# A change to a kernel

A Trainium2 kernel in raw Bass. Each change is traced through the code before it is run; then its result is given, and at the end why.

## The inputs

From the reference program:

~~~python
kernel_name = 'mk_flamingo_gated_d2_seqx_r8_cc2f31'
~~~

The reference program's inputs, by name, type and shape:

~~~text
x: float32 [4, 256, 256]
ctx_512: float32 [4, 256, 64]
g_xattn: float32 [2]
g_ffn: float32 [2]
L0_xattn_Wq: float32 [64, 64]
L0_xattn_Wk: float32 [64, 64]
L0_xattn_gamma_raw: float32 []
L0_ffn_gate_weight: float32 [8, 256]
L0_ffn_gate_up_weights: float32 [8, 352, 256]
L0_ffn_down_weights: float32 [8, 256, 176]
L0_ffn_shared_gate_up: float32 [704, 256]
L0_ffn_shared_down: float32 [256, 352]
L1_xattn_Wq: float32 [2048, 256]
L1_xattn_w_kc_q: float32 [16, 128, 192]
L1_xattn_w_kc_kv: float32 [16, 128, 64]
L1_xattn_W_qr: float32 [16, 192, 64]
L1_xattn_W_kr: float32 [16, 64, 64]
L1_xattn_Wo: float32 [256, 2048]
L1_ffn_gate_w: float32 [256, 16]
L1_ffn_expert_bias: float32 [16]
L1_ffn_shared_gate_w: float32 [256, 128]
L1_ffn_shared_up_w: float32 [256, 128]
L1_ffn_shared_down_w: float32 [128, 256]
L1_ffn_experts_gate_up: float32 [16, 256, 256]
L1_ffn_experts_down: float32 [16, 128, 256]
~~~

## The kernel

This version passes the check below. Parts that the changes do not touch are left out, as marked.

~~~python
from contextlib import ExitStack
import numpy as np
import concourse.bass as bass
from concourse import mybir
F32 = mybir.dt.float32
F32R = mybir.dt.float32r
U32 = mybir.dt.uint32
I32 = mybir.dt.int32
BF16 = mybir.dt.bfloat16
ALU = mybir.AluOpType
ACT = mybir.ActivationFunctionType
AX_X = mybir.AxisListType.X
P = 128
B, S, D = 4, 256, 256
T = B * S
NT = T // P
KD = D // P
# ... lines 18 to 23 left out
NSH = (FS0 + P - 1) // P
N0 = R0 + NSH
# ... lines 26 to 36 left out
H, KH, CQ, R = 16, 128, 192, 64
NPAIR = H // 2
# ... lines 39 to 42 left out
GOFF = KD * 2 * CQ
# ... lines 44 to 46 left out
def build(nc, a, out):
    with ExitStack() as ctx:
# ... lines 49 to 185 left out
        folds = nc.dram_tensor("folds", (NPAIR, P, FW), F32, kind="Internal").ap()
        class Seq:
            def __init__(self, eng, name):
                self.eng, self.sem, self.n = eng, sem(name), 0
# ... lines 190 to 192 left out
            def wait(self):
                self.eng.wait_ge(self.sem, self.n)
# ... lines 195 to 211 left out
        s_f, s_fcp = sems("folds", "done", "parts_copied")
# ... lines 213 to 235 left out
        class Norm:
            def __init__(self, sems_of, i, hf, banks):
                self.i, self.hf, self.banks = i, hf, banks
                self.var, self.root, self.ln, self.tr, self.h, self.l = sems_of
                self.tiles = slice(4 * hf, 4 * hf + 4)
            def stats(self, seq):
# ... lines 242 to 248 left out
                nc.vector.tensor_scalar(var[:, self.tiles], mv[:, self.tiles, 1], EPS, None,
                                        ALU.add).then_inc(self.var, 1)
            def act_root(self, act):
                act.wait_ge(self.var, self.i + 1)
                nc.scalar.activation(root[:, self.tiles], var[:, self.tiles], ACT.Sqrt).then_inc(self.root, 1)
            def scale(self, dve, seq):
# ... lines 255 to 270 left out
            def pe_transpose(self, pe):
# ... lines 272 to 280 left out
            def act_high(self, act):
                for g in range(2):
                    b, h, _ = self.views(g)
                    act.wait_ge(self.tr, 2 * self.i + g + 1)
                    nc.scalar.activation(h, b, ACT.Copy).then_inc(self.h, 1)
            def low(self, dve):
                for g in range(2):
                    b, h, lo = self.views(g)
                    dve.wait_ge(self.h, 2 * self.i + g + 1)
                    nc.vector.tensor_tensor(lo, b, h, ALU.subtract).then_inc(self.l, 1)
            def pe_whole(self, pe):
                pe.wait_ge(self.l, 2 * self.i + 2)
# ... lines 293 to 295 left out
        n_ffn0 = [Norm(later_norm, hf, hf, ((5, 6), (6, 7))[hf]) for hf in range(2)]
        n_att = [Norm(later_norm, 2 + hf, hf, (6, 7)) for hf in range(2)]
        n_ffn1 = [Norm(later_norm, 4 + hf, hf, (0, 1) if hf == 0 else (6, 7)) for hf in range(2)]
# ... lines 299 to 301 left out
        class Router:
            def __init__(self, layer, hf, norm, tbank, lbank, cbank=None):
                self.layer, self.hf, self.norm, self.tbank, self.lbank, self.cbank = layer, hf, norm, tbank, lbank, cbank
                self.ne = (E0, E1)[layer]
                self.lT, self.lTc, self.logit, self.act, self.shift, self.comb, self.cT, self.cTc, self.row, self.rowc = route_sems[layer]
                self.ts = slice(4 * hf, 4 * hf + 4)
                self.lg = bank[lbank][:, 0:4 * self.ne].rearrange("p (t e) -> p t e", e=self.ne)
            def pe_logits(self, pe):
# ... lines 310 to 317 left out
            def act_logits(self, act):
                act.wait_ge(self.lT, self.hf + 1)
                nc.scalar.activation(lgT[0:self.ne, :], bank[self.tbank][0:self.ne, :],
                                     ACT.Copy).then_inc(self.lTc, 1)
            def pe_turn_logits(self, pe):
                pe.wait_ge(self.lTc, self.hf + 1)
                ne = self.ne
                for t in range(4):
                    last = nc.tensor.matmul(bank[self.lbank][:, t * ne:(t + 1) * ne], lgT[0:ne, t * P:(t + 1) * P],
                                            ident[0:ne, 0:ne], start=True, stop=True, is_transpose=True)
                last.then_inc(self.logit, 1)
# ... lines 329 to 346 left out
        def route0_shift(r, dve, seq):
            ts = r.ts
            dve.wait_ge(r.logit, r.hf + 1)
            seq.link(nc.vector.tensor_reduce(rmax[:, ts], r.lg, AX_X, ALU.max))
            nc.vector.tensor_tensor(sel[:, ts, 0:E0], r.lg, wide(rmax[:, ts], E0), ALU.subtract).then_inc(r.shift, 1)
        def route0_choose(r, dve, seq):
# ... lines 353 to 363 left out
        def comb_pe(r, pe):
            pe.wait_ge(r.comb, r.hf + 1)
            for j in range(4):
                last = nc.tensor.matmul(bank[r.cbank][0:E0, j * P:(j + 1) * P], comb[:, 4 * r.hf + j, 0:E0], ident[:],
                                        start=True, stop=True, is_transpose=True)
            last.then_inc(r.cT, 1)
# ... lines 370 to 383 left out
        def choose1(r, dve, seq):
# ... lines 385 to 401 left out
            nc.vector.tensor_tensor(chosen[:, ts, :], ohs[:, ts, 0, :], ohs[:, ts, 1, :],
                                    ALU.add).then_inc(s_chosen, 1)
# ... lines 404 to 491 left out
        def rows_of(dve, seq):
# ... lines 493 to 497 left out
            nc.vector.tensor_tensor(rows_u[:], rows_f[:], past[:], ALU.add).then_inc(s_row_of, 1)
# ... lines 499 to 508 left out
        route = [[Router(0, 0, n_ffn0[0], 5, 6, 7), Router(0, 1, n_ffn0[1], 7, 6, 7)],
                 [Router(1, 0, n_ffn1[0], 1, 2), Router(1, 1, n_ffn1[1], 7, 6)]]
        class Ffn:
            def __init__(self, layer, n, loops):
# ... lines 513 to 521 left out
            def run(self, eng, body, hooks):
                for c in range(2 * self.n - 1):
                    first, count = self.loops[c // self.n]
                    at = c % self.n - first
# ... lines 526 to 534 left out
            def load_gateup(self, sp, st):
                sp.dma_start(raw[st.b][:, 0:GU], self.weights[st.e][:, 0:GU]).then_inc(self.raw_g[st.b], 16)
            def load_down(self, sp, st):
                sp.dma_start(raw[st.b][:, GU:WC], self.weights[st.e][:, GU:WC]).then_inc(self.raw_d[st.b], 16)
# ... lines 539 to 552 left out
            def split_gateup(self, act, st):
                act.wait_ge(self.raw_g[st.b], st.loads * 16)
                nc.scalar.activation(wt_h[st.b][:, 0:GU], raw[st.b][:, 0:GU], ACT.Copy).then_inc(self.wgh, 1)
            def split_down(self, act, st):
                act.wait_ge(self.raw_d[st.b], st.loads * 16)
# ... lines 558 to 561 left out
            def act_high(self, act, st):
                act.wait_ge(self.hid, st.k + 1)
                nc.scalar.activation(hid_h[st.b][:], hid[st.b][:], ACT.Copy).then_inc(self.hh, 1)
# ... lines 565 to 580 left out
            def low(self, eng, vec, st):
                eng.wait_ge(self.hh, st.k + 1)
                vec.tensor_tensor(hid_l[st.b][:], hid[st.b][:], hid_h[st.b][:],
                                        ALU.subtract).then_inc(self.hl, 1)
            def add(self, dve, st):
                dve.wait_ge(self.down, st.k + 1)
                for t in range(4):
                    last = nc.vector.scalar_tensor_tensor(
                        out=x[:, 4 * st.hf + t, :], in0=bank[4 + t // 2][:, (t % 2) * D:(t % 2 + 1) * D],
                        scalar=tg[:, 3:4], in1=x[:, 4 * st.hf + t, :], op0=ALU.mult, op1=ALU.add)
                last.then_inc(self.acc, 1)
# ... lines 592 to 598 left out
            def gateup(self, pe, st):
                for wp, xps in ((wt_h, (xT_h, xT_l)), (wt_l, (xT_h,))):
                    pe.wait_ge(self.wgh if wp is wt_h else self.wgl, st.k + 1)
# ... lines 602 to 616 left out
            def pe_down(self, pe, st):
# ... lines 618 to 620 left out
                for hp, wps in ((hid_h, (wt_h, wt_l)), (hid_l, (wt_h,))):
                    pe.wait_ge(self.hh if hp is hid_h else self.hl, st.k + 1)
# ... lines 623 to 630 left out
            def prog_sp(self, sp, hooks):
# ... lines 632 to 636 left out
                def body(st):
                    if st.loop or st.k + 4 < 2 * self.n:
                        sp.wait_ge(self.wgl, st.k + 3)
                        self.load_gateup(sp, st.plus(4))
                    if st.loop or st.k + 3 < 2 * self.n:
                        sp.wait_ge(self.wdl, st.k + 2)
                        self.load_down(sp, st.plus(3))
                self.run(sp, body, hooks)
            def prog_pool(self, pool, hooks):
                def body(st):
                    if st.loop or st.k + 2 < 2 * self.n:
                        self.low_gateup(pool, st.plus(2))
                    self.low_down(pool, st.plus(1))
                    if self.low_on_pool(st):
                        self.low(pool, nc.gpsimd, st.plus(1))
                self.run(pool, body, hooks)
            def first_lows(self, pool):
                self.low_gateup(pool, Step(self.n, 0))
                self.low_down(pool, Step(self.n, 0))
                self.low_gateup(pool, Step(self.n, 1))
            def prog_act(self, act, hooks, mid):
                def body(st):
                    nx = st.plus(1)
                    if st.loop or st.k + 2 < 2 * self.n:
                        self.split_gateup(act, st.plus(2))
                    self.act_silu(act, nx)
                    if st.loop or st.k:
                        act.wait_ge(self.down, st.k)
                    self.split_down(act, nx)
                    if not st.loop and st.k in mid:
                        mid[st.k]()
                    self.act_high(act, nx)
                self.run(act, body, hooks)
            def first_splits(self, act):
# ... lines 671 to 687 stand in the diff
                    self.hidden(dve, nx)
                    beside(st, 1)
                    if not self.low_on_pool(st):
                        if self.layer == 0 and st.c == N0 - 1:
# ... lines 692 to 697 stand in the diff
                self.n, self.c, self.ii = n, c, ii
                self.loop = ii is not None
                self.hf, self.b = c // n, c % 2
                if self.loop:
                    self.k, self.e, self.loads = ii * 2 + c, ii * 2 + c % n, ii + (c // 2 + 1)
                else:
                    self.k, self.e, self.loads = c, c % n, c // 2 + 1
            def plus(self, d):
                return Step(self.n, self.c + d, self.ii)
        class Blocks:
# ... lines 708 to 720 left out
            def prog_pool(self, pool):
                self.place(pool, 0)
                self.place(pool, 1)
                pool.wait_ge(s_row_of, 1)
                for b in range(NBLK):
                    self.scatter(pool, b)
            def values(self, eng, at, b, top):
                n = min(4, NBLK - b)
                _, got = nc.values_load_multi_w_load_instructions(
                    at[0:1, b:b + n], engines=[eng], min_val=0, max_val=top,
                    skip_runtime_bounds_check_because="the value is held under its limit by the minimum before it")
                return {b + i: v for i, v in enumerate(got)}
# ... lines 733 to 743 left out
            def turn(self, pe, b):
# ... lines 745 to 772 left out
            def prog_pe(self, pe):
# ... lines 774 to 826 left out
            def prog_dve(self, dve):
                for b in range(NBLK + 1):
                    if b >= 1:
                        self.hidden_turned(dve, b - 1)
                    if b < NBLK:
                        self.hidden(dve, b)
            def combine(self, dve, seq):
                for g in range(NT // 2):
                    dve.wait_ge(s_back[g], 32)
                    for t in (2 * g, 2 * g + 1):
                        seq.did(nc.vector.scalar_tensor_tensor(
                            out=x[:, t, :], in0=yback[0][:, t, :], scalar=wts[:, t, 0:1], in1=x[:, t, :],
                            op0=ALU.mult, op1=ALU.add))
                    for t in (2 * g, 2 * g + 1):
                        dve.wait_ge(seq.sem, seq.n - 1)
                        last = nc.vector.scalar_tensor_tensor(
                            out=x[:, t, :], in0=yback[1][:, t, :], scalar=wts[:, t, 1:2], in1=x[:, t, :],
                            op0=ALU.mult, op1=ALU.add)
                        seq.did(last) if t % 2 == 0 else last.then_inc(s_fin, 1)
            def finish_sp(self, sp):
# ... lines 847 to 852 left out
                                         "(t p) d -> p t d", p=P)).then_inc(s_back[g], 16)
                for g in range(NT // 2):
                    sp.wait_ge(s_fin, g + 1)
# ... lines 856 to 862 stand in the diff
        kth, rounds = (TOPK - 1) % 8, (TOPK + 7) // 8
        HN = NT // 2
        def wq_of(b, h, k):
# ... lines 866 to 872 left out
            o = 2 * D + 2 * CQ + 2 * C + h * D
            return pw[b][:, o:o + D]
        def m_of(w, k, j):
# ... lines 876 to 922 stand in the diff
                sp.dma_start(ctx_n[:], a["ctx"]).then_inc(s_ctx, 16)
                sp.dma_start(wqk[:], a["wqk"]).then_inc(s_wqk, 16)
                sp.dma_start(ident[:], a["ident"]).then_inc(s_const, 16)
                sp.dma_start(trigk[:], a["trigk"]).then_inc(s_trigk, 16)
                sp.dma_start(x[:], a["x"]).then_inc(s_x, 16)
                def load_pair(i):
                    pair = (i + 2) % NPAIR
# ... lines 930 to 939 left out
                ffn0.first_loads(sp)
                for i in range(NPAIR - 2):
                    sp.wait_ge(s_f, 3 * (i + 1))
                    load_pair(i + 2)
                    sp.wait_ge(s_fcp, 4 * (i + 1))
                    sp.dma_start(folds[i + 2], w_raw[i % 2][:]).then_inc(s_stored[i % 2], 16)
                def load_folds(i, b):
                    sp.dma_start(w_raw[b][:, 0:GOFF], folds[i][:, 0:GOFF]).then_inc(s_w[b], 16)
                    sp.dma_start(w_raw[b][:, FOFF:FW], folds[i][:, FOFF:FW]).then_inc(s_w[b], 16)
                def load_rope_folds(i, b):
                    sp.dma_start(w_raw[b][:, GOFF:FOFF], folds[i][:, GOFF:FOFF]).then_inc(s_g[b], 16)
                def load_attention():
                    sp.wait_ge(s_upd, B)
                    for b in range(2):
                        sp.wait_ge(s_stored[b], 16 * (NPAIR // 2 - 1))
                    sp.dma_start(cosq[:], a["cosq"]).then_inc(s_trig, 16)
                    sp.dma_start(sinq[:], a["sinq"]).then_inc(s_trig, 16)
                ffn0.prog_sp(sp, {N0: load_attention})
                sp.wait_ge(ffn0.wdl, 2 * N0)
                ffn1.first_loads(sp)
# ... lines 960 to 965 left out
                for i in range(NPAIR - 2, CLEARS):
                    clear_slots(i)
                with sp.Fori(0, (NPAIR - 2) // 2) as ii:
                    for b in range(2):
                        sp.wait_ge(s_wl, ii * (2 * WPARTS) + WPARTS * (b + 1))
                        sp.wait_ge(s_fc, ii * 2 + (b + 1))
                        load_folds(ii * 2 + (b + 2), b)
                        sp.wait_ge(s_rp, ii * (4 * JT) + 2 * JT * (b + 1))
                        load_rope_folds(ii * 2 + (b + 2), b)
                        clear_slots(ii * 2 + b)
                sp.wait_ge(s_rp, NPAIR * 2 * JT)
                sp.dma_start(cst[:], a["route"]).then_inc(s_cst, 16)
# ... lines 978 to 981 left out
            def _(pool):
                nc.gpsimd.memset(hid[0][:], 0.0).then_inc(s_zz, 1)
                nc.gpsimd.memset(blank[:], 0.0).then_inc(s_zz, 1)
                def add_norm(hf):
                    for g in range(2):
# ... lines 987 to 991 left out
                        nc.gpsimd.tensor_tensor(x[:, ts, :], x[:, ts, :], xn[:, ts, :], ALU.add).then_inc(s_x1, 1)
# ... lines 993 to 995 left out
                ffn0.first_lows(pool)
                add_norm(1)
                def low_part(i, b, m):
                    cols = slice(m * WSTEP, (m + 1) * WSTEP)
# ... lines 1000 to 1014 stand in the diff
            def _(pe):
                def fold(i):
                    b = i % 2
                    pe.wait_ge(s_pw[b], 32 * (i // 2 + 1))
                    for k in range(KD):
                        if i:
                            pe.wait_ge(s_fcp, 4 * (i - 1) + k + 1)
# ... lines 1022 to 1025 left out
                    if i:
                        pe.wait_ge(s_fcp, 4 * i)
# ... lines 1028 to 1088 left out
                n_ffn0[0].pe_transpose(pe)
                route[0][0].pe_logits(pe)
                pe.wait_ge(s_ksl, 1)
                ffn0.gateup(pe, ffn0_first)
# ... lines 1093 to 1099 stand in the diff
                def q_step(i, b, n, bk=None):
                    c, j = n // JT, J_OF[n % JT]
                    bk = n % 2 if bk is None else bk
                    if n == 0:
                        pe.wait_ge(s_wl, i * WPARTS + WPARTS)
                    if n >= 2 or not (isinstance(i, int) and i == 0):
                        pe.wait_ge(s_cs, i * 12 + 2 * (n - 1))
                    m = 0
                    for wp, xp in ((w_h, xT_h), (w_h, xT_l), (w_l, xT_h)):
                        for k in range(KD):
                            last = nc.tensor.matmul(bank[bk][:], m_of(wp[b], k, j),
                                                    xp[:, k, c * 512:(c + 1) * 512],
                                                    start=(m == 0), stop=(m == 5))
                            m += 1
                    last.then_inc(s_q, 1)
# ... lines 1115 to 1121 stand in the diff
                    for w in range(2):
                        pe.wait_ge(s_cs, i * 12 + (2 * whole[1] + w + 1))
                        for h, n in enumerate(whole):
# ... lines 1125 to 1128 left out
                        last = nc.tensor.matmul(bank[2][h * C:(h + 1) * C, :], g_of(w_raw[b], 2 + h),
                                                qr[mixed][:, h, :], start=False, stop=True, skip_group_check=True)
                    last.then_inc(s_rp, JT)
                def scores(j, jb, u):
                    if u % 4 == 0:
                        pe.wait_ge(s_ql, j * 2 + (u // 4 + 1))
                    if u >= 2:
                        pe.wait_ge(s_ex, j * 8 + (u - 1))
                    keys = slice((u // 2) * S, (u // 2 + 1) * S)
                    for h in range(2):
                        o = bank[4 + u % 2][:, h * S:(h + 1) * S]
                        q = qs[jb][h][:, u * P:(u + 1) * P]
                        nc.tensor.matmul(o, q, ks_h[:, keys], start=True, stop=False)
# ... lines 1142 to 1153 left out
                def values(j, b):
# ... lines 1155 to 1162 left out
                def project(j, jb, b):
                    if b == 0:
                        pe.wait_ge(s_fc, j + 1)
                    pe.wait_ge(s_xa, j * 4 + (b + 1))
                    pe.wait_ge(s_c, j * 4 + (b + 2))
                    for t in range(2):
# ... lines 1169 to 1208 stand in the diff
                n_ffn1[1].pe_transpose(pe)
                rank_pe(pe, 0)
                route[1][1].pe_logits(pe)
                route[1][1].pe_turn_logits(pe)
                pe.wait_ge(s_slot, 1)
                rank_pe(pe, 1)
                ffn1.gateup(pe, ffn1_second)
                ffn1.pe_down(pe, ffn1_first)
                rows_pe1(pe)
                ffn1.pe_down(pe, ffn1_second)
                pe.wait_ge(ffn1.hid, 2)
                pe.wait_ge(ffn1.acc, 2)
                blocks.prog_pe(pe)
            @block.scalar
            def _(act):
# ... lines 1224 to 1245 left out
                def fold_out(i):
# ... lines 1247 to 1249 left out
                    for k in range(KD):
                        act.wait_ge(s_f, 3 * i + k + 1)
                        nc.scalar.activation(f[:, k * 2 * CQ:(k + 1) * 2 * CQ], bank[2 + k][:, 0:2 * CQ],
                                             ACT.Copy).then_inc(s_fcp, 1)
                    act.wait_ge(s_f, 3 * i + 3)
                    nc.scalar.activation(f[:, GOFF:FOFF], bank[4][:, 0:FOFF - GOFF], ACT.Copy).then_inc(s_fcp, 1)
                    last = nc.scalar.activation(f[:, FOFF:FW], bank[7][:, D:2 * D], ACT.Copy)
                    last.then_inc(s_fcp, 1)
# ... lines 1258 to 1263 left out
                for g in range(NT // 2):
                    nc.scalar.activation(sig[:, 2 * g:2 * g + 2, :], sim[:, 2 * g:2 * g + 2, :],
                                         ACT.Sigmoid, scale=1.0 / 16.0).then_inc(s_sig, 1)
# ... lines 1267 to 1282 left out
                ffn0.act_silu(act, ffn0_first)
                route0_act(route[0][0], act)
                ffn0.act_high(act, ffn0_first)
                fold_out(NPAIR - 2)
                fold_out(NPAIR - 1)
                def q_high(i, b, c):
                    act.wait_ge(s_rp, i * 6 + (3 * c + 3))
                    for h in range(2):
                        last = nc.scalar.activation(qs[b][h][0:C, c * 512:(c + 1) * 512],
                                                    bank[2][h * C:(h + 1) * C, :], ACT.Copy)
                    last.then_inc(s_qh, 1)
                def exps(j, u):
                    act.wait_ge(s_nm, j * 8 + (u + 1))
                    for h in range(2):
                        last = nc.scalar.activation(ex[u % 2][:, h, :], bank[4 + u % 2][:, h * S:(h + 1) * S],
                                                    ACT.Exp, bias=negm[:, u % 2, h:h + 1],
                                                    accum_out=den[:, u % 2, h:h + 1])
                    last.then_inc(s_ex, 1)
                def normalise(j, u):
                    act.wait_ge(s_rd, j * 8 + (u + 1))
                    nc.scalar.activation(pn[u % 2][:, 1, :], ex[u % 2][:, 1, :], ACT.Copy,
                                         scale=rden[:, u % 2, 1:2]).then_inc(s_pn[1], 1)
                def probs_out(j, u):
                    act.wait_ge(s_tr, j * 8 + (u + 1))
                    r = u % 2
                    nc.scalar.activation(pT2[(u // 2) % 2][:, :, :, r * P:(r + 1) * P],
                                         bank[6][:].rearrange("p (h k n) -> p h k n", h=2, k=2),
                                         ACT.Copy).then_inc(s_ev, 1)
                def values_high(j, b):
                    act.wait_ge(s_av, j * 4 + (b + 1))
                    nc.scalar.activation(cv[b % 2][:], bank[7][:, 0:S], ACT.Copy).then_inc(s_c, 1)
                def high_part(i, b, loads, m):
                    cols = slice(m * WSTEP, (m + 1) * WSTEP)
                    if m == 0 and isinstance(i, int) and i < 2:
                        act.wait_ge(s_fcp, 4 * NPAIR)
                    elif m == 0:
                        act.wait_ge(s_w[b], (loads - 1) * 32)
# ... lines 1320 to 1358 stand in the diff
                    ffn1.first_splits(act)
                    ffn1.split_down(act, ffn1_second)
# ... lines 1361 to 1368 stand in the diff
                n_ffn1[1].act_high(act)
                route[1][1].act_logits(act)
                route1_act(route[1][1], act)
                for k in (ffn1_first, ffn1_second):
                    ffn1.act_silu(act, k)
                    ffn1.act_high(act, k)
                blocks.prog_act(act)
            @block.vector
            def _(dve):
# ... lines 1378 to 1380 left out
                c4 = ctx_n[:].rearrange("p (b r) d -> p b r d", b=B)
                k4 = kvc[:].rearrange("p (b r) d -> p b r d", b=B)
                s4 = kvs[:].rearrange("p (b r) d -> p b r d", b=B)
                hc = C // 2
                def tab(which, lo, hi):
                    return trigk[:, which, :, lo:hi].unsqueeze(1).broadcast_to([P, B, 2, hi - lo])
# ... lines 1387 to 1389 left out
                for h in range(2):
                    last = nc.vector.tensor_tensor(kv[:, :, h * C:(h + 1) * C], kvc[:], kvs[:], ALU.add)
# ... lines 1392 to 1416 left out
                def update(g, bk):
                    dve.wait_ge(s_adjT, g + 1)
                    dve.wait_ge(s_x1, g + 1)
                    nc.vector.scalar_tensor_tensor(
                        out=x[:, 2 * g:2 * g + 2, :], in0=bank[bk][:].rearrange("p (t n) -> p t n", t=2),
                        scalar=cc[:, 2:3], in1=x[:, 2 * g:2 * g + 2, :],
                        op0=ALU.mult, op1=ALU.add).then_inc(s_upd, 1)
# ... lines 1424 to 1435 left out
                n_ffn0[0].stats(seq)
                n_ffn0[0].scale(dve, seq)
# ... lines 1438 to 1442 left out
                n_ffn0[0].low(dve)
                n_l0att[1].scale(dve, seq)
                ffn0.hidden(dve, ffn0_first)
                route0_shift(route[0][0], dve, seq)
                ffn0.low(dve, nc.vector, ffn0_first)
                route0_choose(route[0][0], dve, seq)
# ... lines 1449 to 1458 left out
                def topk_round(st, part):
                    if part == 1 and st.c < rounds - 1:
                        find_eight(st.k + 1)
                        if st.loop or st.c < rounds - 2:
# ... lines 1463 to 1467 left out
                def update_second_half():
                    update(2, 6)
# ... lines 1470 to 1478 stand in the diff
                def second_rows():
                    norm_first_half()
                    dve.wait_ge(route[0][1].rowc, 2)
                def first_cos_sin():
# ... lines 1483 to 1489 stand in the diff
                    j = J_OF[n % JT]
                    to = [qr[n][:, w, :].rearrange("p (b s) -> p b s", b=2) for w in range(2)]
# ... lines 1492 to 1503 left out
                def q_low(i, b, c):
                    dve.wait_ge(s_qh, i * 2 + (c + 1))
                    for h in range(2):
                        cols = slice(c * 512, (c + 1) * 512)
                        last = nc.vector.tensor_tensor(qs[b][h][C:P, cols], bank[2][h * C:(h + 1) * C, :],
                                                       qs[b][h][0:C, cols], ALU.subtract)
                    last.then_inc(s_ql, 1)
                def maxima(j, u):
                    dve.wait_ge(s_sc, j * 8 + (u + 1))
                    nc.vector.tensor_reduce(negm[:, u % 2, :], bank[4 + u % 2][:].rearrange(
                        "p (h n) -> p h n", h=2), AX_X, ALU.max, negate=True).then_inc(s_nm, 1)
                def inverse(j, u):
                    dve.wait_ge(s_ex, j * 8 + (u + 1))
                    nc.vector.reciprocal(rden[:, u % 2, :], den[:, u % 2, :]).then_inc(s_rd, 1)
                def normalise(j, u):
                    dve.wait_ge(s_rd, j * 8 + (u + 1))
                    nc.vector.tensor_scalar(pn[u % 2][:, 0, :], ex[u % 2][:, 0, :], rden[:, u % 2, 0:1], None,
                                            ALU.mult).then_inc(s_pn[0], 1)
                def add(j, b):
                    dve.wait_ge(s_y, j * 4 + (b + 1))
                    nc.vector.scalar_tensor_tensor(
# ... lines 1525 to 1565 stand in the diff
                n_ffn1[1].scale(dve, seq)
                choose1(route[1][0], dve, seq)
                n_ffn1[1].low(dve)
                slots(dve, seq, 0)
                choose1(route[1][1], dve, seq)
                slots(dve, seq, 1)
                compact(dve, seq)
                ffn1.hidden(dve, ffn1_first)
                owners(seq)
                ffn1.low(dve, nc.vector, ffn1_first)
                place(dve, seq)
                ffn1.hidden(dve, ffn1_second)
                ffn1.add(dve, ffn1_first)
                rows_of(dve, seq)
                ffn1.low(dve, nc.vector, ffn1_second)
                ffn1.add(dve, ffn1_second)
                pick_weights(seq)
                blocks.prog_dve(dve)
                dve.wait_ge(ffn1.acc, 2)
# ... lines 1585 to 1589 left out
def constants():
    sq, cq = rope_tables(S, CQ)
    half = CQ // 2
    turned = (np.arange(CQ) + half) % CQ
    sign = np.where(np.arange(CQ) < half, 1.0, -1.0).astype(np.float32)
# ... lines 1595 to 1659 left out
        cut = [[m[:, 0:P] for m in both[0]], [m[:, P:CQ] for m in both[0]],
               [m[:, 0:C] for m in both[1]], [m[:, C:CQ] for m in both[1]]]
# ... lines 1662 to 1676 left out
~~~

## The check

Each version is built for the chip and then run in the instruction-level simulator with its race detector on. The run must end, and the outputs must be finite and agree with the reference within bounds. A version can fail by a data race, a semaphore race, a deadlock, NaN or inf, wrong values, a read of memory that it has not written, or a refusal by the build. The simulator fills memory that was never written with NaN and refuses most reads of bytes that still belong to an earlier tile.

## Change 1, to the kernel above

~~~diff
--- before.py
+++ after.py
@@ -671,17 +671,22 @@
                 self.split_gateup(act, Step(self.n, 0))
                 self.split_down(act, Step(self.n, 0))
                 self.split_gateup(act, Step(self.n, 1))
-            def prog_pe(self, pe, hooks, mid):
+            def prog_pe(self, pe, hooks, mid, before_turn):
                 def body(st):
+                    turn = not st.loop and st.c == self.n - 1
+                    if turn:
+                        self.pe_down(pe, st)
+                        before_turn()
                     self.gateup(pe, st.plus(1))
                     if not st.loop and st.c in mid:
                         mid[st.c]()
                     if self.layer == 0 and not st.loop and st.e == 0:
                         self.clear_sum(pe, st.hf)
-                    self.pe_down(pe, st)
+                    if not turn:
+                        self.pe_down(pe, st)
                 self.run(pe, body, hooks)
                 self.pe_down(pe, Step(self.n, 2 * self.n - 1))
-            def prog_dve(self, dve, hooks, beside):
+            def prog_dve(self, dve, hooks, beside, before_sum=lambda: None):
                 def body(st):
                     nx = st.plus(1)
                     beside(st, 0)
@@ -692,6 +697,7 @@
                             dve.wait_ge(self.hl, st.k + 1)
                         self.low(dve, nc.vector, nx)
                 self.run(dve, body, hooks)
+                before_sum()
                 self.add_sum(dve, 1)
         class Step:
             def __init__(self, n, c, ii=None):
@@ -856,7 +862,7 @@
                     sp.dma_start(out[:, 2 * g:2 * g + 2, :], x[:, 2 * g:2 * g + 2, :]).then_inc(s_out, 16)
                 sp.wait_ge(s_out, 16 * (NT // 2))
         blocks = Blocks()
-        ffn0 = Ffn(0, N0, ((0, 0), (5, 4)))
+        ffn0 = Ffn(0, N0, ((0, 0), (0, 0)))
         ffn1 = Ffn(1, 1, ())
         ffn0_first, ffn1_first, ffn1_second = Step(N0, 0), Step(1, 0), Step(1, 1)
         s_top, s_rep = sems("topk", "eight_found", "eight_taken")
@@ -876,47 +882,62 @@
             return w[:, k * 2 * CQ + j * P:k * 2 * CQ + (j + 1) * P]
         def g_of(w, j):
             return w[:, GOFF + j * C:GOFF + (j + 1) * C]
-        Q_AT, FIRST_Q_AT = {0: 1, 1: 2, 2: 3, 3: 4, 7: 5}, {0: 1, 1: 2, 4: 3, 5: 4, 7: 5}
         J_OF = (0, 2, 1)
-        EARLY = 11
-        R_AT, FIRST_R_AT = {4: 0, 10: 1}, {2: 0, 9: 1}
-        QH_AT = {6: 0, 11: 1}
+        Q_AT, FIRST_Q_AT = {1: 1, 2: 2, 3: 3, 5: 4, 6: 5}, {1: 2, 4: 3, 5: 4, 6: 5}
+        COS_AT, FIRST_COS_AT = {0: 0, 1: 1, 2: 2, 4: 3, 5: 4, 6: 5}, {1: 2, 4: 3, 5: 4, 6: 5}
+        NEXT_Q_AT, R_AT, FIRST_R_AT = 7, 4, 2
+        Q_OUT_AT, LAST_Q_OUT_AT, F_AT, W_AT = 5, 1, 4, {1: 0, 4: 1}
+        WPARTS, WSTEP = 2, GOFF // 2
+        NU, LAST_SLOTS = NT, 4
         Q3_AT = {m: n for n, m in FIRST_Q_AT.items()}[JT]
-        def is_first(i):
-            return isinstance(i, int) and i == 0
-        def q_of(n, i, do_q):
-            m = (FIRST_Q_AT if is_first(i) else Q_AT).get(n) if do_q else None
-            return None if is_first(i) and m == 1 else m
-        def r_of(n, i, do_q):
-            return (FIRST_R_AT if is_first(i) else R_AT).get(n) if do_q else None
-        def f_here(n, i, do_q):
-            return do_q and n == F_AT and not (isinstance(i, int) and i == 0)
-        def w_here(n, i, do_q):
-            return do_q and n in W_AT and not (isinstance(i, int) and i in (0, NPAIR - 1))
-        def early(n, i, do_q):
-            return do_q and n == EARLY and not (isinstance(i, int) and i == NPAIR - 1)
-        F_AT, W_AT = 3, {2: 0, 6: 1}
-        WPARTS, WSTEP = 2, GOFF // 2
-        LAG = 2
-        SLOTS = 10 + LAG
-        VALUES_AT = {2 * b + 2 + LAG: b for b in range(B)}
-        PROJECT_AT = {2 * b + 3 + LAG: b for b in range(B)}
-        NU = NT
-        def run_pairs(slot, eng, first, tail):
-            for n in range(SLOTS):
+        TURNED, VALUES, PROJECTED = 2, 4, 5
+        class Lap:
+            def __init__(self, i, b, loads, first=False, softmax=True, rest=True, q=True, more=True):
+                self.i, self.b, self.loads, self.first = i, b, loads, first
+                self.softmax, self.rest, self.q, self.more = softmax, rest, q, more
+            def unit(self, n, lag):
+                if n >= lag:
+                    return (self.i - 1, 1 - self.b, n - lag) if self.softmax else None
+                return (self.i - 2, self.b, n - lag + NU) if self.rest else None
+            def batch(self, n, lag):
+                at = self.unit(n, lag)
+                return None if at is None or at[2] % 2 else (at[0], at[1], at[2] // 2)
+            def q_tile(self, n):
+                return (FIRST_Q_AT if self.first else Q_AT).get(n) if self.q else None
+            def cos_tile(self, n):
+                return (FIRST_COS_AT if self.first else COS_AT).get(n) if self.q else None
+            def rope(self, n):
+                if self.q and n == (FIRST_R_AT if self.first else R_AT):
+                    return self.i, self.b, self.loads, 0
+                return (self.i - 1, 1 - self.b, None, 1) if self.softmax and n == 0 else None
+            def q_out(self, n):
+                if self.q and n == Q_OUT_AT:
+                    return self.i, self.b, 0
+                return (self.i - 1, 1 - self.b, 1) if self.softmax and n == LAST_Q_OUT_AT else None
+            def weights(self, n):
+                return W_AT.get(n) if self.more and not self.first else None
+            def projection(self, n):
+                return self.q and n == F_AT and not self.first
+        def run_laps(slot, eng, first, last):
+            for n in range(NU):
                 if n in first:
                     first[n]()
-                slot(n, 0, 0, 1, False, True)
-            with eng.Fori(0, (NPAIR - 2) // 2) as ii:
+                slot(n, Lap(0, 0, 1, first=True, softmax=False, rest=False))
+            for n in range(NU):
+                slot(n, Lap(1, 1, 1, rest=False))
+            with eng.Fori(0, (NPAIR - 4) // 2) as ii:
                 for h in range(2):
-                    for n in range(SLOTS):
-                        slot(n, ii * 2 + (1 + h), (1 + h) % 2, ii + (1 + h), True, True)
-            for n in range(SLOTS):
-                slot(n, NPAIR - 1, (NPAIR - 1) % 2, NPAIR // 2, True, True)
-            for n in range(SLOTS):
-                if n in tail:
-                    tail[n]()
-                slot(n, NPAIR, NPAIR % 2, NPAIR // 2 + 1, True, False)
+                    for n in range(NU):
+                        slot(n, Lap(ii * 2 + (2 + h), h, ii + 2))
+            for i in (NPAIR - 2, NPAIR - 1):
+                for n in range(NU):
+                    slot(n, Lap(i, i % 2, i // 2 + 1, more=i < NPAIR - 1))
+            for n in range(NU):
+                slot(n, Lap(NPAIR, 0, None, q=False, more=False))
+            for n in range(LAST_SLOTS):
+                if n in last:
+                    last[n]()
+                slot(n, Lap(NPAIR + 1, 1, None, q=False, more=False, softmax=False))
         with nc.Block() as block:
             @block.sync
             def _(sp):
@@ -1000,15 +1021,16 @@
                     pool.wait_ge(s_wh, i * WPARTS + (m + 1))
                     nc.gpsimd.tensor_tensor(w_l[b][:, cols], w_raw[b][:, cols], w_h[b][:, cols],
                                             ALU.subtract).then_inc(s_wl, 1)
-                def slot(n, i, b, loads, do_s, do_q):
-                    if w_here(n, i, do_q):
-                        low_part(i + 1, 1 - b, W_AT[n])
+                def slot(n, lap):
+                    m = lap.weights(n)
+                    if m is not None:
+                        low_part(lap.i + 1, 1 - lap.b, m)
                 def first_low_parts(i):
                     for m in range(WPARTS):
                         low_part(i, i, m)
                 pool.wait_ge(ffn0.hl, 1)
-                ffn0.prog_pool(pool, {N0 + 4: lambda: first_low_parts(0), 2 * N0 - 5: lambda: first_low_parts(1)})
-                run_pairs(slot, pool, {SLOTS - 1: lambda: ffn1.first_lows(pool)}, {})
+                ffn0.prog_pool(pool, {N0 + 4: lambda: first_low_parts(0), 2 * N0 - 4: lambda: first_low_parts(1)})
+                run_laps(slot, pool, {NU - 1: lambda: ffn1.first_lows(pool)}, {})
                 ffn1.low_down(pool, ffn1_second)
                 blocks.prog_pool(pool)
             @block.tensor
@@ -1093,7 +1115,10 @@
                 route[0][0].pe_turn_logits(pe)
                 fold(6)
                 fold(7)
-                pe.wait_ge(s_fcp, 4 * NPAIR)
+                pe.wait_ge(s_fcp, 7 * (NPAIR - 1) + KD)
+                def first_comb():
+                    pe.wait_ge(s_fcp, 4 * NPAIR)
+                    comb_pe(route[0][0], pe)
                 def transposed_second_half():
                     add_transposed(2, 6)
                     add_transposed(3, 7)
@@ -1115,7 +1140,7 @@
                 def rope_step(i, b, loads, c):
                     if c == 0:
                         pe.wait_ge(s_g[b], loads * 16)
-                    if not (is_first(i) and c == 0):
+                    if not ((isinstance(i, int) and i == 0) and c == 0):
                         pe.wait_ge(s_ql, i * 2 + c)
                     whole = [c * JT + m for m in range(JT) if J_OF[m] != 1]
                     mixed = [c * JT + m for m in range(JT) if J_OF[m] == 1][0]
@@ -1169,40 +1194,42 @@
                         last = nc.tensor.matmul(bank[3][:, t * D:(t + 1) * D], cv[b % 2][:, t * P:(t + 1) * P],
                                                 fo[jb][:], start=True, stop=True)
                     last.then_inc(s_y, 1)
-                def slot(n, i, b, loads, do_s, do_q):
-                    j, jb = i - 1, 1 - b
-                    if early(n, i, do_q):
-                        q_step(i + 1, 1 - b, 0)
-                    if do_s and n < NU:
-                        scores(j, jb, n)
-                    r, m = r_of(n, i, do_q), q_of(n, i, do_q)
-                    if r is not None:
-                        rope_step(i, b, loads, r)
-                        if do_s and n in VALUES_AT:
-                            values(j, VALUES_AT[n])
-                    if do_s and LAG <= n < NU + LAG:
-                        transpose_probs(j, n - LAG)
+                def slot(n, lap):
+                    unit, rope, batch = lap.unit(n, 0), lap.rope(n), lap.batch(n, VALUES)
+                    if unit:
+                        scores(*unit)
+                    if rope:
+                        rope_step(*rope)
+                        if batch:
+                            values(batch[0], batch[2])
+                    unit = lap.unit(n, TURNED)
+                    if unit:
+                        transpose_probs(unit[0], unit[2])
+                    m = lap.q_tile(n)
                     if m is not None:
-                        q_step(i, b, m)
-                    if do_s and n in VALUES_AT and r is None:
-                        values(j, VALUES_AT[n])
-                    if do_s and n in PROJECT_AT:
-                        project(j, jb, PROJECT_AT[n])
+                        q_step(lap.i, lap.b, m)
+                    if n == NEXT_Q_AT and lap.more:
+                        q_step(lap.i + 1, 1 - lap.b, 0)
+                    if batch and not rope:
+                        values(batch[0], batch[2])
+                    batch = lap.batch(n, PROJECTED)
+                    if batch:
+                        project(*batch)
                 def first_q_step():
                     n_att[0].pe_whole(pe)
                     q_step(0, 0, 0, 6)
                 pe.wait_ge(s_zr, 1)
                 ffn0.prog_pe(pe, {1: lambda: rows_pe(route[0][0], pe),
-                                  N0 - 4: transposed_second_half, N0 - 2: lambda: n_ffn0[1].pe_transpose(pe),
-                                  N0 - 1: lambda: route[0][1].pe_logits(pe),
+                                  N0 - 4: transposed_second_half,
                                   N0 + 3: lambda: rows_pe(route[0][1], pe),
-                                  N0 + 4: lambda: n_att[0].pe_transpose(pe), 2 * N0 - 4: first_q_step,
-                                  2 * N0 - 3: lambda: q_step(0, 0, 1, 7)},
-                             {0: lambda: comb_pe(route[0][0], pe), N0 - 1: lambda: route[0][1].pe_turn_logits(pe),
-                              N0 + 2: lambda: comb_pe(route[0][1], pe)})
-                run_pairs(slot, pe, {Q3_AT - 1: lambda: n_att[1].pe_transpose(pe),
-                                     Q3_AT: lambda: n_att[1].pe_whole(pe)},
-                          {10: lambda: n_ffn1[0].pe_transpose(pe)})
+                                  2 * N0 - 5: lambda: n_att[0].pe_transpose(pe)},
+                             {0: first_comb, N0 - 2: lambda: n_ffn0[1].pe_transpose(pe),
+                              N0 - 1: lambda: route[0][1].pe_turn_logits(pe),
+                              N0 + 2: lambda: comb_pe(route[0][1], pe), 2 * N0 - 2: first_q_step},
+                             lambda: route[0][1].pe_logits(pe))
+                q_step(0, 0, 1, 7)
+                run_laps(slot, pe, {Q3_AT - 1: lambda: n_att[1].pe_transpose(pe), Q3_AT: lambda: n_att[1].pe_whole(pe)},
+                         {2: lambda: n_ffn1[0].pe_transpose(pe)})
                 route[1][0].pe_logits(pe)
                 route[1][0].pe_turn_logits(pe)
                 ffn1.gateup(pe, ffn1_first)
@@ -1320,39 +1347,44 @@
                     nc.scalar.activation(w_h[b][:, cols], w_raw[b][:, cols], ACT.Copy).then_inc(s_wh, 1)
                 def high_f(i, b):
                     nc.scalar.activation(fo[b][:], w_raw[b][:, FOFF:FW], ACT.Copy).then_inc(s_fc, 1)
-                def slot(n, i, b, loads, do_s, do_q):
-                    j = i - 1
-                    if do_s and 1 <= n <= NU:
-                        normalise(j, n - 1)
-                    if do_s and LAG <= n < NU + LAG:
-                        probs_out(j, n - LAG)
-                    if do_q and n in QH_AT:
-                        q_high(i, b, QH_AT[n])
-                    if do_s and n < NU:
-                        exps(j, n)
-                    if f_here(n, i, do_q):
-                        high_f(i, b)
-                    if w_here(n, i, do_q):
-                        high_part(i + 1, 1 - b, loads + b, W_AT[n])
-                    if do_s and n in VALUES_AT:
-                        values_high(j, VALUES_AT[n])
+                def slot(n, lap):
+                    unit = lap.unit(n, 1)
+                    if unit:
+                        normalise(unit[0], unit[2])
+                    unit = lap.unit(n, TURNED)
+                    if unit:
+                        probs_out(unit[0], unit[2])
+                    half = lap.q_out(n)
+                    if half:
+                        q_high(*half)
+                    unit = lap.unit(n, 0)
+                    if unit:
+                        exps(unit[0], unit[2])
+                    if lap.projection(n):
+                        high_f(lap.i, lap.b)
+                    m = lap.weights(n)
+                    if m is not None:
+                        high_part(lap.i + 1, 1 - lap.b, lap.loads + lap.b, m)
+                    batch = lap.batch(n, VALUES)
+                    if batch:
+                        values_high(batch[0], batch[2])
                 def first_high_parts(i):
                     for m in range(WPARTS):
                         high_part(i, i, 1, m)
                     if i == 0:
                         high_f(0, 0)
-                def after_transposition():
-                    n_att[0].act_high(act)
-                    first_high_parts(0)
                 def second_rows():
                     comb_act(route[0][1], act)
                     rows_act(route[0][1], act)
+                def norm_second_half():
+                    n_ffn0[1].act_high(act)
+                    route[0][1].act_logits(act)
                 ffn0.prog_act(act, {1: lambda: rows_act(route[0][0], act),
-                                    N0 - 3: lambda: n_ffn0[1].act_root(act), N0 - 2: lambda: n_ffn0[1].act_high(act),
-                                    N0 - 1: lambda: route[0][1].act_logits(act),
+                                    N0 - 3: lambda: n_ffn0[1].act_root(act),                                     N0 - 1: norm_second_half,
                                     N0: lambda: route0_act(route[0][1], act),
-                                    N0 + 3: lambda: n_att[0].act_root(act), N0 + 4: after_transposition,
-                                    2 * N0 - 5: lambda: first_high_parts(1)},
+                                    N0 + 3: lambda: n_att[0].act_root(act), N0 + 4: lambda: first_high_parts(0),
+                                    2 * N0 - 5: lambda: n_att[0].act_high(act),
+                                    2 * N0 - 4: lambda: first_high_parts(1)},
                               {0: lambda: comb_act(route[0][0], act), N0 + 2: second_rows})
                 def split_first_tile():
                     act.wait_ge(ffn0.down, 2 * N0)
@@ -1361,8 +1393,8 @@
                 act.sem_inc(s_ev, 1)
                 act.sem_inc(s_c, 1)
                 n_att[1].act_root(act)
-                run_pairs(slot, act, {Q3_AT - 1: lambda: n_att[1].act_high(act), 9: split_first_tile},
-                          {9: lambda: n_ffn1[0].act_root(act), 10: lambda: n_ffn1[0].act_high(act)})
+                run_laps(slot, act, {Q3_AT - 1: lambda: n_att[1].act_high(act), NU - 1: split_first_tile},
+                         {1: lambda: n_ffn1[0].act_root(act), 2: lambda: n_ffn1[0].act_high(act)})
                 n_ffn1[1].act_root(act)
                 route[1][0].act_logits(act)
                 route1_act(route[1][0], act)
@@ -1470,9 +1502,9 @@
                     update(3, 7)
                     dve.wait_ge(s_upd, B)
                     n_ffn0[1].stats(seq)
-                def shift_second_half():
+                def low_second_half():
+                    n_ffn0[1].low(dve)
                     ffn0.add_sum(dve, 0)
-                    route0_shift(route[0][1], dve, seq)
                 def norm_first_half():
                     dve.wait_ge(ffn0.acc, 1)
                     n_att[0].stats(seq)
@@ -1483,7 +1515,7 @@
                     dve.wait_ge(s_trig, 32)
                     cos_sin(0, 0, 6)
                 def cos_sin(i, n, bk=None):
-                    if not is_first(i):
+                    if not (isinstance(i, int) and i == 0):
                         dve.wait_ge(s_rp, i * (2 * JT) + JT * (n // JT) - JT)
                     dve.wait_ge(s_q, i * 6 + (n + 1))
                     q2 = bank[n % 2 if bk is None else bk][:].rearrange("p (b s) -> p b s", b=2)
@@ -1525,41 +1557,41 @@
                         out=x[:, 2 * b:2 * b + 2, :], in0=bank[3][:].rearrange("p (t d) -> p t d", t=2),
                         scalar=tg[:, 1:2], in1=x[:, 2 * b:2 * b + 2, :],
                         op0=ALU.mult, op1=ALU.add).then_inc(s_xa, 1)
-                def slot(n, i, b, loads, do_s, do_q):
-                    j = i - 1
-                    if do_s and 1 <= n <= NU:
-                        inverse(j, n - 1)
-                    if do_s and n < NU:
-                        maxima(j, n)
-                    if do_s and 1 <= n <= NU:
-                        normalise(j, n - 1)
-                    if do_q and n in QH_AT:
-                        q_low(i, b, QH_AT[n])
-                    m = q_of(n, i, do_q)
+                def slot(n, lap):
+                    unit, before = lap.unit(n, 0), lap.unit(n, 1)
+                    if before:
+                        inverse(before[0], before[2])
+                    if unit:
+                        maxima(unit[0], unit[2])
+                    if before:
+                        normalise(before[0], before[2])
+                    half = lap.q_out(n)
+                    if half:
+                        q_low(*half)
+                    m = lap.cos_tile(n)
                     if m is not None:
-                        cos_sin(i, m)
-                    if early(n, i, do_q):
-                        cos_sin(i + 1, 0)
-                    if do_s and n in PROJECT_AT:
-                        add(j, PROJECT_AT[n])
+                        cos_sin(lap.i, m)
+                    batch = lap.batch(n, PROJECTED)
+                    if batch:
+                        add(batch[0], batch[2])
                 find_eight(0)
                 take_eight(0)
                 ffn0.prog_dve(dve, {2: lambda: dve.wait_ge(route[0][0].rowc, 1),
                                     N0 - 5: threshold_second_half, N0 - 4: update_second_half,
-                                    N0 - 3: lambda: n_ffn0[1].scale(dve, seq), N0 - 2: lambda: n_ffn0[1].low(dve),
-                                    N0: shift_second_half, N0 + 1: lambda: route0_choose(route[0][1], dve, seq),
+                                    N0 - 3: lambda: n_ffn0[1].scale(dve, seq), N0 - 1: low_second_half,
+                                    N0: lambda: route0_shift(route[0][1], dve, seq), N0 + 1: lambda: route0_choose(route[0][1], dve, seq),
                                     N0 + 2: second_rows, N0 + 3: lambda: n_att[0].scale(dve, seq),
-                                    N0 + 4: lambda: n_att[0].low(dve), 2 * N0 - 4: first_cos_sin,
-                                    2 * N0 - 3: lambda: cos_sin(0, 1, 7)}, topk_round)
+                                    2 * N0 - 5: lambda: n_att[0].low(dve)}, topk_round, first_cos_sin)
                 dve.sem_inc(s_xa, 1)
                 dve.wait_ge(ffn0.acc, 2)
                 n_att[1].stats(seq)
+                cos_sin(0, 1, 7)
                 n_att[1].scale(dve, seq)
                 def norm_for_ffn():
                     dve.wait_ge(s_xa, (NPAIR - 1) * B + 3)
                     n_ffn1[0].stats(seq)
-                run_pairs(slot, dve, {Q3_AT - 1: lambda: n_att[1].low(dve)},
-                          {8: norm_for_ffn, 9: lambda: n_ffn1[0].scale(dve, seq), 10: lambda: n_ffn1[0].low(dve)})
+                run_laps(slot, dve, {Q3_AT - 1: lambda: n_att[1].low(dve)},
+                         {0: norm_for_ffn, 1: lambda: n_ffn1[0].scale(dve, seq), 2: lambda: n_ffn1[0].low(dve)})
                 dve.wait_ge(s_xa, NPAIR * B + 1)
                 dve.wait_ge(s_rp, NPAIR * 2 * JT)
                 n_ffn1[1].stats(seq)
~~~

### Trace

1. Hunks in order.
   - `prog_pe` gains `before_turn` and runs `pe_down` before `gateup` at c = n-1. `prog_dve` gains `before_sum`.
   - `ffn0` loops become `((0, 0), (0, 0))`, so both halves are unrolled.
   - The slot tables are replaced by `Lap` and `run_laps`: 8-slot laps with lags, tables Q_AT, COS_AT, R_AT, W_AT, F_AT.
   - Pool: `slot` rewritten, and the second `first_low_parts` moves to hook 2*N0-4.
   - PE preamble: `pe.wait_ge(s_fcp, 4 * NPAIR)` becomes `pe.wait_ge(s_fcp, 7 * (NPAIR - 1) + KD)`. The old wait moves into `first_comb`.
   - PE: `is_first` inlined in `rope_step`; `slot` and its hooks rewritten (banks 2, 3, 6, 7, 0/1, 4/5).
   - ACT: `slot` and its hooks rewritten (fo, w_h, qs).
   - DVE: hooks moved, `cos_sin` guard inlined, `slot` rewritten.

2. Laps. NPAIR = H // 2 = 8. Laps are i = 0, 1; then the loop with (8-4)//2 = 2 trips of two, i = 2..5; then 6, 7, 8, and four slots of lap 9. In lap 9, with softmax False, lag 2 gives units 6, 7 at n = 0, 1; lag 4 gives batches 2, 3 at n = 0, 2; lag 5 gives batches 2, 3 at n = 1, 3. Every unit of pair 7 is covered once. Loads are 1, 1, 2, 2, 3, 3, 4, 4 for pairs 0..7, matching `s_g[b]` at `loads * 16`.

3. Does the rope order still match `s_rp`? It runs pair 0 half 0 in lap 0 slot 2, pair 0 half 1 in lap 1 slot 0, pair 1 half 0 in lap 1 slot 4. `rope_step` waits `s_ql >= i*2 + c`: pair 0 half 1 needs 1, given by `q_low` in lap 0 slot 5. Pair 1 half 0 needs 2, given by `q_low(0, 0, 1)` in lap 1 slot 1, which waits `s_qh`, which waits `s_rp >= 6`, reached at PE slot 0. There is no cycle, and bank 2 is protected.

4. q tiles. `q_step(i, b, n)` waits `s_cs >= i*12 + 2*(n-1)`. In a middle lap, tile 3 at slot 3 needs cos tile 1 (DVE slot 1), tile 4 at slot 5 needs cos tile 2, and the next pair's tile 0 at slot 7 needs `(i+1)*12 - 2`, that is cos tile 4 of pair i at slot 5. The order of `s_q` and `s_cs` is the same on both queues. `cos_sin` tile 3 waits `s_rp >= 6i`, met at PE slot 0 of the same lap.

5. Is `fo[b]` rewritten while an earlier projection reads it? `high_f(lap.i, lap.b)` is at ACT slot 4; the last `project` of pair i-2 is at PE slot 3. ACT slot 4 first runs `probs_out`, which waits `s_tr` for unit 2, transposed on PE in slot 4 after that project. The Trainium skill's TensorE page says matmuls complete in program order, so the read is over by then.

6. `w_h` of pair i+1 overwrites pair i-1's buffer at ACT slot 1. In that slot `q_high(i-1, ..., 1)` comes first and waits `s_rp >= 6i`, which follows all q tiles of pair i-1. `pT2[(u // 2) % 2]` is rewritten for u = 4 only after `s_tr` of PE slot 6, past the values of batch 0 in slot 4. Both hold.

7. The turn. At c = N0-1 PE runs `pe_down(N0-1)`, `pe_logits`, `gateup(N0)`, then `pe_turn_logits`. ACT's hook at N0-1 waits the transposition (PE mid at N0-2), then `lT` from `before_turn`. The high half of hidden step N0-1 comes from ACT body N0-2, ahead of that hook. The body of `low_on_pool` is left out, but the order shown has no loop of waits.

8. The PE preamble wait: `pe.wait_ge(s_fcp, 7 * (NPAIR - 1) + KD)`. KD = D // P = 256 // 128 = 2 and NPAIR = 8, so the threshold is 7*7 + 2 = 51. What raises `s_fcp`? In `fold_out(i)`, the loop `for k in range(KD)` ends in `.then_inc(s_fcp, 1)`, giving 2; the GOFF:FOFF copy gives 1; `last.then_inc(s_fcp, 1)` gives 1. That is 4 per fold.

9. Could another place raise it higher? Some lines are left out, among them the first lines of `fold_out`, so the count is tested against the readers. `fold(i)` waits `4 * (i - 1) + k + 1` and `4 * i`; SP waits `4 * (i + 1)` before storing fold i's parts in `folds[i + 2]`; ACT's `high_part` waits `4 * NPAIR` for all copies. All fit four increments per fold and a total of 32 after `fold_out(NPAIR - 1)`. For fold 7 with its two k copies, the count is 28 + 2 = 30. The value 51 lies 19 past the final count, and no printed later code touches `s_fcp`.

10. Following the stop: PE halts after `fold(7)`, before `ffn0.prog_pe`. ACT finishes `fold_out(6)` and `fold_out(7)`, bringing `s_fcp` to 32, then needs PE's `gateup` of step 1 for `act_silu`. DVE's next `hidden` and Pool's `hl` lows depend on the same chain, and SP stalls on `wgl` and `wdl` credit. No engine can raise `s_fcp`, so PE never resumes. This holds on every schedule.

11. Remaining places. `first_comb` waits 32, which is reachable but comes after the stalled wait. `first_cos_sin` as `before_sum` reads bank 6, written by `first_q_step` in mid 2*N0-2 on PE, which comes before the final sum. `q_step(0, 0, 1, 7)` uses bank 7 after `n_att[0].pe_whole` has waited for its lows, and `n_att[1].scale` follows `cos_sin(0, 1, 7)` on DVE. None of these yields an earlier failure.

12. Weighing: the lap schedule holds on the printed lines, while the wait for 51 on a semaphore whose final count is 32 cannot be met. It comes before any new lap code on PE, so it would be met first. The forecast is a hang with TensorE parked on `s_fcp`.

Verdict before the run: it deadlocks (chance of passing: 2 in 100).

### Result

The version deadlocked.

~~~text
DeadlockException: Deadlock detected!
simulate(): machine quiescent with 36 timeline(s) still parked — deadlock:
  core 0 I-110: parked on SemWait { wait: SyncWait { sync_type: semaphore, id: 226, ant_name: Some("l0_ffn_down_l_ready"), wait_mode: sem_ge_imm, wait_value: Some(2), wait_reg: None }, receive_overhead_ns: 0 }
  core 0 I-1191: parked on SemWait { wait: SyncWait { sync_type: semaphore, id: 138, ant_name: Some("folds_parts_copied"), wait_mode: sem_ge_imm, wait_value: Some(51), wait_reg: None }, receive_overhead_ns: 12 }
  core 0 I-4687: parked on SemWait { wait: SyncWait { sync_type: semaphore, id: 227, ant_name: Some("l0_ffn_gateup_done"), wait_mode: sem_ge_imm, wait_value: Some(2), wait_reg: None }, receive_overhead_ns: 8 }
  core 0 I-603: parked on SemWait { wait: SyncWait { sync_type: semaphore, id: 225, ant_name: Some("l0_ffn_down_h_ready"), wait_mode: sem_ge_imm, wait_value: Some(2), wait_reg: None }, receive_overhead_ns: 35 }
[cut]
~~~

## Trying a fix

Steps 8 to 10 found it: I-1191 is parked on `folds_parts_copied` for 51, the preamble's `7 * (NPAIR - 1) + KD`. Four increments per fold make the wanted count 4*7 + 2 = 30, when fold 7's copies of banks 2 and 3 are done.

~~~diff
--- before.py
+++ after.py
@@ -1116,5 +1116,5 @@
                 fold(6)
                 fold(7)
-                pe.wait_ge(s_fcp, 7 * (NPAIR - 1) + KD)
+                pe.wait_ge(s_fcp, 4 * (NPAIR - 1) + KD)
                 def first_comb():
                     pe.wait_ge(s_fcp, 4 * NPAIR)
~~~

The count 30 is reached inside `fold_out(NPAIR - 1)`, so TensorE enters `prog_pe`. Banks 4 and 7 of the last fold stay guarded by `first_comb`, which waits for 32 before its transposes and before `pe_down`. The risk is that `gateup`, whose banks are left out, needs more than banks 2 and 3, or that the new laps hide a fault which the early stop covered. The printed waits of the laps traced clean, so a pass is likely. Chance of passing: 88 in 100.

The patched version failed with a data race.

~~~text
PsumBankConflict: PSUM bank conflict (core 0): PE WRITE(bank5) and the earlier Activation READ(bank5) both use PSUM bank 5, partitions 0-31, and nothing orders them: the earlier instruction is Activation instruction #239 and engine PE is only synchronized with Activation instructions through #237. Two engines may not access one 2048-byte PSUM bank within the same 32-partition quadrant at the same time, reads included and whether or not their bytes overlap (here partitions 0-127 on Activation and 0-127 on PE): the bank is one single-ported RAM per partition and the hardware does not arbitrate. On trn2 the NEFF runs to completion and NRT reports TRAINIUM_NC_ERROR_TYPE_PSUM_COLLISION (NRT_EXEC_COMPLETED_WITH_ERR, code 1004), a colliding read can return corrupted data and a colliding Activation or DVE write is mostly dropped; measured for every pairing of a PE write, an Activation read or write and a DVE read or write in one block, clean across quadrants and across banks. Order the two with a semaphore wait, or put them on different banks. (neuron-cc's scheduler fences such pairs, in a p
~~~

### A second try, on top of the first

The first fault is gone: TensorE passes the wait for 30, and a fault that it hid now shows. The message, cut at its end, has TensorE writing bank 5 beside ScalarE read #239, known only through #237. That read is likely in `exps` of unit 7, two activations on bank 4 + 7 % 2 = 5. `scores` waits on `s_ex` only for `u >= 2`. Eight-slot laps put unit 1 of the next pair, also bank 5, in slot 1, before unit 7 is transposed there; slot 0 turned only unit 6. The old twelve-slot laps transposed unit 7 first. The wait must cross pairs: `j * 8 + (u - 1)` gives 8j for unit 1, exactly unit 7's exponentials. Unit 0's 8j - 1 likewise names unit 6, reader of bank 4. Only pair 0 has no predecessor.

~~~diff
--- before.py
+++ after.py
@@ -1158,5 +1158,5 @@
                     if u % 4 == 0:
                         pe.wait_ge(s_ql, j * 2 + (u // 4 + 1))
-                    if u >= 2:
+                    if u >= 2 or not (isinstance(j, int) and j == 0):
                         pe.wait_ge(s_ex, j * 8 + (u - 1))
                     keys = slice((u // 2) * S, (u // 2 + 1) * S)
~~~

TensorE now starts each bank 4 or 5 score write after the exponentials that last read that bank, across pairs too. The counts 8j - 1 and 8j are raised in ScalarE slots 6 and 7 of the lap before, which need no TensorE work from the new lap, so no cycle is added. The form matches the guard in `q_step`. What remains is another lap-boundary or left-out bank hazard hidden so far, or a wrong reading of #239. Chance of passing: 83 in 100.

The patched version passed the check.

The pass confirms both waits together: the hang and the bank 5 conflict are gone, and the laps stay as the change set them. The patched version was not run on a chip. For unit 0 the wait adds order that `project` already gives, as batch 1's `s_c` follows `exps` of unit 6; testing `u >= 1` would do. The first try's "The printed waits of the laps traced clean" is false for unit 1. The message does not name `exps`, but the last two versions differ only in this wait on `s_ex`, which on the printed lines `exps` alone raises.

## Why change 1 failed

The first rule comes from the code: a wait above the sum of all increments is never met. Before the change the preamble asked for `4 * NPAIR` = 32, which is reached.

The second rule is on the Trainium skill's PSUM page: two engines may not access one bank within the same 32-partition quadrant at the same time, so a semaphore must order them. Before the change PE ran `project` for batch 3 in slot 11 of the same lap, and its wait on `s_c` needs `values_high` of ScalarE's slot 10, which follows `exps` of unit 7 in slot 7; the next pair's scores came only after it. Eight-slot laps took that order away, and `u >= 2` had no wait in its place.

A chip would hang too on the first fault (not run): the Trainium skill's page on debugging hangs names unsatisfiable semaphore waits as a cause. With that cured, the same PSUM page makes the second a `PSUM_COLLISION` when the accesses meet.

The trace in hindsight. The forecast of a deadlock was right. Steps 8 and 9 decided it: 51 against 32, 19 too many, checked through the other waits on `s_fcp`. The result settles step 9's doubt about a hidden increment. Its "no printed later code touches `s_fcp`" holds only for raising it: `first_comb` and `high_part` still wait on it.

Step 12, "the lap schedule holds on the printed lines", is false, and the first try's run bears that out. In `scores` units 0 and 1 had no `s_ex` wait. At the end of slot 7 PE has waited only for `s_ex` of j * 8 + 6, units 0 to 5. Unit 6 in bank 4 is covered by `project`; no printed line covered unit 7 in bank 5. Steps 2 to 6 never tested these banks, and the hang hid them.

Step 7 rested on left-out lines. The patched version passed with its order of the turn unchanged.

To carry over. When a change alters a semaphore threshold written as a formula, evaluate it with the real constants and compare it with the total of all increments on that semaphore; a multiplier has to match the increments per trip, here four per `fold_out`. When a change shortens a pipelined lap, check each reused bank across the lap boundary too, since a wait that skips the first units may have leaned on the slots that were removed.
